# A change to a kernel

A Trainium2 kernel in raw Bass. Each change is traced through the code before it is run; then its result is given, and at the end why.

## The inputs

From the reference program:

~~~python
kernel_name = 'mk_seq_preln_d2_jaxref_r8_10a7f3'
~~~

The reference program's inputs, by name, type and shape:

~~~text
L0_attn_x: float32 [4, 512, 256]
L0_attn_Wq: float32 [256, 256]
L0_attn_Wk: float32 [256, 256]
L0_attn_Wv: float32 [256, 256]
L0_attn_Wo: float32 [256, 256]
L0_ffn_W_up: float32 [1024, 256]
L0_ffn_W_gate: float32 [1024, 256]
L0_ffn_W_down: float32 [256, 1024]
L1_attn_w_qkv: float32 [768, 256]
L1_attn_b_qkv: float32 [768]
L1_attn_w_out: float32 [256, 256]
L1_attn_b_out: float32 [256]
L1_ffn_gate_w: float32 [16, 256]
L1_ffn_gate_b: float32 [16]
L1_ffn_w1_shared: float32 [256, 176]
L1_ffn_w2_shared: float32 [176, 256]
L1_ffn_w3_shared: float32 [256, 176]
L1_ffn_w1_routed: float32 [16, 256, 176]
L1_ffn_w2_routed: float32 [16, 176, 256]
L1_ffn_w3_routed: float32 [16, 256, 176]
~~~

## The kernel

This version passes the check below. Parts that the changes do not touch are left out, as marked.

~~~python
# ... lines 1 to 4 stand in the diff
ACT = mybir.ActivationFunctionType
F32 = mybir.dt.float32
F32R = mybir.dt.float32r
BF16 = mybir.dt.bfloat16
X = mybir.AxisListType.X
P = 128
D = 256
KH = D // P
B, T = 4, 512
TJ = T // P
NTOK = B * T
# ... lines 16 to 21 left out
NE, EH = 16, 176
HID = NE * EH
TOP_K = 4
PAIR = 2 * P
NPAIRS = 1 + HID // PAIR
GROUP = 16
# ... lines 28 to 30 left out
LOGIT_PAD = 20
# ... lines 32 to 35 left out
V_BANK = 2
WO_BANK = (4, 5, 0, 1)
HALF = T // 2
ROUTER_PARTS = 7
ROUTER_PAIR = 1
LN0_AGGR = 3
LAG = 2
T_BANK, PO_BANK = 6, 7
LOGIT_BANK = PO_BANK
# ... lines 45 to 70 left out
UNITS = [x for x in ORDER if x[0] in ("score", "scoreT")]
TURNS = [x for x in ORDER if x[0].startswith("turn")]
TURN_READS = {"turn_k": 2, "turn_q": 1, "turn_shifted_q": 1, "turn_out": 1}
N_TURN_READS = sum(TURN_READS[k] for k, _, _ in TURNS)
# ... lines 75 to 84 stand in the diff
def unit_slot(unit):
    return UNITS.index(unit) % 3
def load_expert_step(sp, wstage, u, slot, w1, w3, w2, done):
# ... lines 88 to 95 stand in the diff
        def sem(name):
            return ctx.enter_context(nc.semaphore(name))
        ps = ctx.enter_context(nc.psum_tensor("ps", [P, 8, 512], F32))
        wq0 = sb("wq0", [P, 2, KH, 3 * D], F32R)
        wo0s = sb("wo0s", [P, 2, KH, D], F32R)
        wq1 = sb("wq1", [P, 2, KH, 3 * D], F32R)
        wo1s = sb("wo1s", [P, 2, KH, D], F32R)
        gws = sb("gws", [P, 2, KH, NE], F32R)
        tup = sb("tup", [P, KH, FF], F32R)
        tgate = sb("tgate", [P, KH, FF], F32R)
        tdown = sb("tdown", [P, FM, D], F32R)
# ... lines 107 to 111 left out
        tnhalf = sb("tnhalf", [P, 3])
        tsgd = sb("tsgd", [P, 1])
# ... lines 114 to 121 stand in the diff
        epsc = sb("epsc", [P, TJ])
        halfc = sb("halfc", [P, TJ])
        xin = sb("xin", [P, TJ, D])
        xres = sb("xres", [P, TJ, D])
        xn = sb("xn", [P, TJ, D])
        xt = sb("xt", [P, 2, KH, T], F32R)
        xt0 = sb("xt0", [P, 2, KH, T], F32R)
        vh = sb("vh", [P, TJ, NH, 32])
        ka = sb("ka", [P, 4, T], F32R)
        kb = sb("kb", [P, 4, T], F32R)
# ... lines 132 to 138 stand in the diff
        vareps = sb("vareps", [P, 2, TJ])
        rstd = sb("rstd", [P, 2, TJ])
        negm = sb("negm", [P, 2, TJ, 2])
        zinv = sb("zinv", [P, TJ, 4])
        nm1 = sb("nm1", [P, TJ])
# ... lines 144 to 160 stand in the diff
        ptr = big[:, 4096:8192].rearrange("p (l m t) -> p l m t", l=2, m=TJ)
        q1 = qv[:, 0:2 * T].rearrange("p (a t) -> p a t", a=2)
# ... lines 163 to 167 left out
        def by_tokens(bank):
            return ps[:, bank].rearrange("p (k t) -> p k t", k=KH)
# ... lines 170 to 172 left out
        split = sem("split")
# ... lines 174 to 236 left out
        out1_psum = sem("out1_psum")
        bias_added = sem("bias_added")
# ... lines 239 to 253 stand in the diff
        def staged(n):
            rows, cols = loads[n].shape
            c = rows // P
            return stage[:, n % 2, 0:c * cols].rearrange("p (c n) -> p c n", c=c)
# ... lines 258 to 260 left out
        def _(sp):
            def load_weights(n):
                sp.dma_start(staged(n), loads[n].rearrange("(c p) n -> p c n", p=P)).then_inc(
                    w_loaded[n % 2], 16)
            sp.dma_start(xin[:], x[0:T, :].rearrange("(j p) n -> p j n", p=P)).then_inc(x_loaded, 16)
            load_weights(0)
            load_weights(1)
            sp.dma_start(bqk[:], bqk1).then_inc(bias_loaded, 16)
            sp.dma_start(bv[:], bv1).then_inc(bias_loaded, 16)
            sp.dma_start(bo[:], bo1.to_broadcast([P, D])).then_inc(bias_loaded, 16)
            sp.dma_start(gb[:], gate_b.to_broadcast([P, NE])).then_inc(bias_loaded, 16)
            sp.wait_ge(qkv0_split, 2)
            load_weights(2)
            for n in range(3, len(loads)):
                sp.wait_ge(split_end, n - 2)
                load_weights(n)
            def batch(b, more):
                x3_rows = x3_d[bass.ts(b, T), :].rearrange("(j p) n -> p j n", p=P)
                if more:
                    x_rows = x[bass.ts(b + 1, T), :].rearrange("(j p) n -> p j n", p=P)
                    sp.wait_ge(x1_ready, b * TJ + TJ)
                    sp.dma_start(xin[:], x_rows).then_inc(x_loaded, 16)
                sp.wait_ge(x3_ready, b * TJ + TJ)
                sp.dma_start(x3_rows, xres[:]).then_inc(x3_stored, 16)
            with sp.Fori(0, B - 1) as b:
                batch(b, True)
# ... lines 287 to 294 stand in the diff
            def rstd_of(count, k):
                for g in range(2):
                    tiles = slice(2 * g, 2 * g + 2)
                    pool.wait_ge(aggr_done[k], TJ * count - 2 + 2 * g)
                    pool.tensor_tensor(vareps[:, k, tiles], mv[:, k, tiles, 1], epsc[:, tiles], ALU.add)\
# ... lines 300 to 303 left out
            pool.memset(ident[:], 0.0).then_inc(const_zero, 1)
# ... lines 305 to 310 left out
            for m in (ident, identb):
                pool.affine_select(out=m[:], in_=m[:], compare_op=ALU.not_equal, fill=1.0, base=0,
                                   pattern=[[-1, P]], channel_multiplier=1).then_inc(consts, 1)
            pool.affine_select(out=mask_q[:], in_=mask_q[:], compare_op=ALU.is_ge, fill=NEG, base=0,
                               pattern=[[-1, P]], channel_multiplier=1).then_inc(consts, 1)
            pool.affine_select(out=mask_k[:], in_=mask_k[:], compare_op=ALU.is_ge, fill=NEG, base=0,
                               pattern=[[1, P]], channel_multiplier=-1).then_inc(consts, 1)
# ... lines 318 to 358 left out
            def rest(b, more):
# ... lines 360 to 369 left out
                pool.tensor_tensor(xres[:], xres[:], bo[:].rearrange("p (a n) -> p a n", a=1).to_broadcast([P, TJ, D]),
                                   ALU.add).then_inc(bias_added, 1)
                if more:
                    pool.wait_ge(ctx_psum, b * 2 + 2)
                    pool.tensor_tensor(pfence[:], epsc[:, 0:1], epsc[:, 0:1], ALU.add)
# ... lines 375 to 377 left out
            prepare_weights()
            pool.wait_ge(bias_loaded, 64)
# ... lines 380 to 385 stand in the diff
                dve.bn_stats(stats[:, k, j], src[:, j]).then_inc(stats_done[k], 1)
            def aggregate(count, k, tiles):
                dve.wait_ge(stats_done[k], TJ * count - TJ + tiles[-1] + 1)
                dve.memset(fence[:], 0.0)
                for j in tiles:
                    dve.bn_aggr(mv[:, k, j], stats[:, k, j]).then_inc(aggr_done[k], 1)
            def normalised(count, k, src):
                for j in range(TJ):
                    if j % 2 == 0:
                        dve.wait_ge(rstd_done[k], 2 * count - 1 + j // 2)
                    dve.tensor_scalar(xn[:, j], src[:, j], mv[:, k, j, 0:1], rstd[:, k, j:j + 1],
                                      ALU.subtract, ALU.mult).then_inc(xn_ready[k], 1)
# ... lines 398 to 424 left out
            def attention(b, first):
                for event in ORDER:
# ... lines 427 to 434 left out
                    elif kind == "score":
# ... lines 436 to 438 left out
                        dve.tensor_reduce(negm[:, p % 2, u], ps[:, 2 * s:2 * s + 2, 0:P * (u + 1)], X, ALU.max,
                                          negate=True).then_inc(max_done, 1)
                        if u == TJ - 1:
# ... lines 442 to 445 left out
                            dve.tensor_tensor(qkt[:, :, 2 * p:2 * p + 2, AUX + 1], negm[:, p % 2],
                                              aux.bitcast(F32), ALU.subtract).then_inc(m_ready, 1)
                        if first and (p, u) in TERNARY_AT:
                            k = TERNARY_AT.index((p, u))
                            w = (tup, tgate, tdown)[k]
                            dve.wait_ge(below_done, k + 1)
                            dve.scalar_tensor_tensor(w[:, :, :].rearrange("p c n -> p (c n)"), stage[:, (UP + k) % 2],
# ... lines 453 to 459 stand in the diff
                        rows = ps[:, T_BANK].rearrange("p (j h c) -> p j h c", j=TJ, h=4)
                        dve.reciprocal(zinv[:], rows[:, :, :, HD]).then_inc(zinv_done, 1)
                        dve.wait_ge(zinv_done, b * 4 + g + 1)
                        dve.tensor_tensor(xn[:, :, 4 * HD * g:4 * HD * (g + 1)].rearrange("p j (h c) -> p j h c", h=4),
                                          rows[:, :, :, 0:HD],
                                          zinv[:].rearrange("p j (h a) -> p j h a", a=1).to_broadcast([P, TJ, 4, HD]),
                                          ALU.mult).then_inc(turn_read, 1)
# ... lines 467 to 471 left out
                for j in range(TJ):
                    dve.wait_ge(attn_psum, b * TJ + j + 1)
                    dve.tensor_tensor(xres[:, j], ps[:, WO_BANK[j], 0:D], xin[:, j], ALU.add).then_inc(x1_ready, 1)
                    if j:
                        tile_statistics(b, 1, j - 1, x1_ready)
            def feed_forward(b, more):
                for m in range(FM):
# ... lines 479 to 483 left out
                    dve.tensor_tensor(hid[:, r], ps[:, 2 * r + 1], gated[:, r], ALU.mult).then_inc(hid_done, 1)
# ... lines 485 to 502 left out
            def second_attention(b):
# ... lines 504 to 531 left out
                for g in range(2):
                    for c in range(2):
                        dve.wait_ge(pt1_hi, b * 4 + 2 * g + c + 1)
                        at = (slice(None), slice(2 * c, 2 * c + 2), slice(HALF * g, HALF * (g + 1)))
                        dve.tensor_tensor(ptr[:, 1][at], by_tokens(4 + 2 * g + c), ptr[:, 0][at].bitcast(F32),
                                          ALU.subtract).then_inc(pt1_lo, 1)
                for g in range(2):
                    dve.wait_ge(ctx_hi, b * 4 + 2 * g + 2)
                    for kh in range(KH):
                        dve.scalar_tensor_tensor(xt[:, 1, kh, HALF * g:HALF * (g + 1)], by_tokens(g)[:, kh],
                                                 bv[:, kh:kh + 1], xt[:, 0, kh, HALF * g:HALF * (g + 1)].bitcast(F32),
                                                 ALU.add, ALU.subtract).then_inc(ctx_lo, 1)
                for j in range(TJ):
# ... lines 545 to 547 left out
                    dve.tensor_tensor(xres[:, j], ps[:, 4 + j, 0:D], xres[:, j], ALU.add).then_inc(x3_ready, 1)
                    if j:
                        tile_statistics(b, 3, j - 1, x3_ready)
# ... lines 551 to 592 stand in the diff
                for g in range(2):
                    low_tokens(b, XT_LN1, g)
# ... lines 595 to 616 left out
            dve.tensor_tensor(wq0[:, 1], staged(0), wq0[:, 0].bitcast(F32), ALU.subtract).then_inc(qkv0_split, 1)
# ... lines 618 to 621 left out
            dve.wait_ge(bias_loaded, 64)
            with dve.Fori(0, B - 1) as b:
# ... lines 624 to 631 stand in the diff
                act.wait_ge(xt_psum, b * 2 * NXT + 2 * t + kh + 1)
                act.activation(xt[:, 0, kh], ps[:, XT_BANK[t] + kh], ACT.Copy).then_inc(xt_hi, 1)
            def high_tokens(b, t, g):
                at = slice(HALF * g, HALF * (g + 1))
                act.wait_ge(xt_psum, b * 2 * NXT + 2 * t + g + 1)
                act.activation(xt[:, 0, :, at], by_tokens(XT_BANK[t] + g), ACT.Copy).then_inc(xt_hi, 1)
            def high_halves0(b):
                for g in range(2):
                    at = slice(HALF * g, HALF * (g + 1))
                    act.wait_ge(xt0_psum, b * 2 + g + 1)
                    act.activation(xt0[:, 0, :, at], by_tokens(XT0_BANK + g), ACT.Copy).then_inc(xt0_hi, 1)
            def high_heads(b):
                for j in range(TJ):
                    act.wait_ge(qk_psum, b * TJ + j + 1)
                    bank = ps[:, j].rearrange("p (h a c) -> p h a c", h=2 * NH, a=1)
                    act.activation(qkt[:, j, 0:NH, 0:AUX].rearrange("p h (a c) -> p h a c", c=HD)[:, :, 0:3:2],
                                   bank[:, 0:NH].to_broadcast([P, NH, 2, HD]), ACT.Copy).then_inc(qk_hi, 1)
                    act.activation(qkt[:, j, NH:2 * NH, 0:AUX].rearrange("p h (a c) -> p h a c", c=HD)[:, :, 0:2],
                                   bank[:, NH:2 * NH].to_broadcast([P, NH, 2, HD]), ACT.Copy).then_inc(qk_hi, 1)
            def copy_values0(b):
                for g in range(2):
                    act.wait_ge(v_psum, b * 2 + g + 1)
                    act.activation(vh[:, 2 * g:2 * g + 2, :, 0:HD],
# ... lines 655 to 666 stand in the diff
                for event in ORDER:
                    kind, p, u = event
                    if kind in ("turn_k", "turn_q", "turn_shifted_q"):
                        if kind == "turn_k":
# ... lines 671 to 673 left out
                        elif kind == "turn_q":
# ... lines 675 to 682 left out
                        rows = P // 2 if kind == "turn_k" else P
                        act.activation(to, ps[0:rows, T_BANK], ACT.Copy).then_inc(turn_read, 1)
# ... lines 685 to 768 left out
            def keep_norm3(b):
                act.wait_ge(xt_lo, b * 2 * NXT + 2 * NXT)
                act.dma_start(xt4[:, bass.ts(b, 2 * KH)].bitcast(F32), xt[:].rearrange("p l k t -> p (l k) t").bitcast(F32))\
                    .then_inc(kept, 16)
                act.wait_ge(logits_psum, b + 1)
                act.activation(elog[0:NE], ps[0:NE, LOGIT_BANK], ACT.Exp, scale=-1.0).then_inc(elog_done, 1)
            loaded(act, 0)
            act.activation(wq0[:, 0], staged(0), ACT.Copy).then_inc(qkv0_split, 1)
# ... lines 777 to 780 left out
            act.wait_ge(bias_loaded, 64)
            with act.Fori(0, B - 1) as b:
# ... lines 783 to 790 stand in the diff
                for j in range(TJ):
                    mm = pe.transpose(ps[:, bank + kh, P * j:P * (j + 1)], src[:, j, P * kh:P * (kh + 1)], ident[:])
                mm.then_inc(xt_psum, 1)
            def turn_norm(bank, done, ready, count):
                for j in range(TJ):
                    pe.wait_ge(ready, count + j + 1)
                    for kh in range(KH):
                        mm = pe.transpose(by_tokens(bank + j // 2)[:, kh, P * (j % 2):P * (j % 2 + 1)],
                                          xn[:, j, P * kh:P * (kh + 1)], ident[:])
                    if j % 2:
                        mm.then_inc(done, 1)
            def halves_ready(b, t):
                for kh in range(KH):
                    pe.wait_ge(xt_lo, b * 2 * NXT + 2 * t + kh + 1)
            def product(out, left, right, start=True, stop=True):
                terms = [(l, r, kh) for kh in range(KH) for l, r in ((0, 0), (1, 0), (0, 1))]
                for n, (l, r, kh) in enumerate(terms):
                    mm = pe.matmul(out, left(l, kh), right(r, kh), start=start and n == 0,
# ... lines 809 to 826 left out
            def turn_probs(b):
                pe.wait_ge(probs_ready, b + 1)
                for j in range(TJ):
                    mm = pe.transpose(ps[0:NE, PO_BANK, P * j:P * (j + 1)], probs[:, j], ident[:])
                mm.then_inc(probt_psum, 1)
            def turn_norm3(b):
                turn_norm(XT_BANK[XT_LN3], xt_psum, xn_ready[1], b * 12 + 2 * TJ)
            def attention(b, first):
# ... lines 835 to 838 left out
                for event in ORDER:
# ... lines 840 to 856 left out
                    elif kind in ("score", "scoreT"):
# ... lines 858 to 867 left out
                        for h, keys in enumerate((ka, kb)):
                            if kind == "score":
# ... lines 870 to 872 left out
                                mm = pe.matmul(ps[:, 2 * s + h, d:d + P], identb[:], mask_q[:],
                                               start=False, stop=True)
                            else:
# ... lines 876 to 878 left out
                                mm = pe.matmul(ps[:, 2 * s + h, 0:P], identb[:], mask_k[:],
                                               start=False, stop=True)
                        mm.then_inc(scored if kind == "score" else scored_t, 1)
                    elif kind == "value":
# ... lines 883 to 885 left out
                        if n == 0 and not first:
                            pe.wait_ge(route, (b - 1) * N_ROUTE + 1)
                        if p % 2 == 0 and u == 0 and p:
                            pe.wait_ge(out_copied, b * 4 + p // 2)
                        for h in range(2):
                            at = 32 * (2 * (p % 2) + h)
                            mm = pe.matmul(ps[at:at + 32, PO_BANK, P * u:T], vh[:, u, 2 * p + h],
# ... lines 893 to 899 stand in the diff
                        pe.wait_ge(turn_read, b * N_TURN_READS + turn_reads(("turn_out", 1, 0)))
                        turn_half(XT_BANK[XT_Z], 0, xn)
                if not first:
                    turn_probs(b - 1)
# ... lines 904 to 906 left out
                for kh in range(KH):
                    pe.wait_ge(xt_lo, b * 2 * NXT + 2 * XT_Z + kh + 1)
                    for j in range(TJ):
                        for l, r in ((0, 0), (1, 0), (0, 1)):
                            mm = pe.matmul(ps[:, WO_BANK[j], 0:D], x_tile(j)(l, kh), wo0s[:, r, kh],
                                           start=kh == 0 and l == 0 and r == 0, stop=kh == 1 and r == 1)
                        if kh == 1:
                            mm.then_inc(attn_psum, 1)
                if not first:
                    pe.wait_ge(probt_ready, b)
# ... lines 917 to 943 left out
            def second_attention(b, more):
# ... lines 945 to 957 left out
                for j in range(TJ):
                    product(ps[:, j], lambda part, kh: qk1[:, part, kh, P * j:P * (j + 1)],
                            lambda part, kh: qk1[:, part, 2 + kh]).then_inc(s1_psum, 1)
                values(2)
                values(3)
                for j in range(TJ):
# ... lines 964 to 966 left out
                    for i in range(TJ):
                        mm = pe.transpose(by_tokens(4 + 2 * (j // 2) + i // 2)[:, i % 2, P * (j % 2):P * (j % 2 + 1)],
                                          p1[:, j, P * i:P * (i + 1)], ident[:])
                    mm.then_inc(pt1_psum, 1)
                for g in range(2):
                    pe.wait_ge(pt1_lo, b * TJ + 2 * g + 2)
                    for hh in range(KH):
                        at = slice(HALF * g, HALF * (g + 1))
                        for i in range(TJ):
                            for l, r in ((0, 0), (1, 0), (0, 1)):
                                mm = pe.matmul(by_tokens(g)[:, hh], v1[:, l, i, P * hh:P * (hh + 1)], ptr[:, r, i, at],
                                               start=i == 0 and l == 0 and r == 0, stop=i == TJ - 1 and r == 1)
                        if hh == KH - 1:
                            mm.then_inc(ctx_psum, 1)
                pe.wait_ge(split_end, 3)
                for j in range(TJ):
# ... lines 983 to 989 stand in the diff
                    .then_inc(logits_psum, 1)
            def turn_logits(b):
                pe.wait_ge(elog_done, b + 1)
                for j in range(TJ):
                    mm = pe.transpose(ps[:, LOGIT_BANK, P * j:P * (j + 1)], elog[:, P * j:P * (j + 1)], ident[:])
                mm.then_inc(logits_turned, 1)
            def rest(b, more):
# ... lines 997 to 1002 left out
                if more:
# ... lines 1004 to 1010 stand in the diff
            pe.wait_ge(qkv0_split, 2)
# ... lines 1012 to 1016 left out
            with pe.Fori(0, B - 1) as b:
# ... lines 1018 to 1044 stand in the diff
        w_hi = sem("e_w_hi")
        w_lo = sem("e_w_lo")
# ... lines 1047 to 1053 left out
        y_used = sem("y_used")
        half_psum = sem("half_psum")
        acc_zeroed = sem("acc_zeroed")
        acc_done = sem("acc_done")
# ... lines 1058 to 1061 left out
        SUM_BANKS = ((6, 7), (2, 5))
# ... lines 1063 to 1071 left out
        def _(sp):
            def load_routing(u, slot):
                for s in range(2):
                    at = (2 * u + s - 2) * (P // GROUP)
                    rows = routing_d[bass.ds(at, P // GROUP), :].rearrange("(g a) n -> g a n", a=1)
                    sp.dma_start(routing[:, slot, s], rows.to_broadcast([P // GROUP, GROUP, NTOK]))\
                        .then_inc(routing_loaded[slot], 16)
            def load(u, slot):
                sp.wait_ge(y_ready, NU * (u - 1))
                load_expert_step(sp, wstage, u, slot, w1, w3, w2, w_loaded[slot])
                load_routing(u, slot)
            sp.wait_ge(kept, 32 * B)
            load_routing(1, 1)
            sp.dma_start(x3[:], x3_d.rearrange("(j p) n -> p j n", p=P)).then_inc(x3_loaded, 16)
            with sp.Fori(1, LOOPS + 1) as k:
                load(2 * k, 0)
                load(2 * k + 1, 1)
            for c in range(B):
                sp.wait_ge(summed, c + 1)
                sp.dma_start(out[bass.ts(c, T), :].rearrange("(j p) n -> p j n", p=P),
                             x3[:, TJ * c:TJ * (c + 1)]).then_inc(stored, 16)
# ... lines 1093 to 1107 stand in the diff
                    pool.wait_ge(y_hi, NU * u + n + 1)
                    pool.tensor_tensor(ys[:, n % 4, 1], y[:, n % 2], ys[:, n % 4, 0].bitcast(F32), ALU.subtract)\
# ... lines 1110 to 1124 stand in the diff
                    act.wait_ge(up_psum, NU * u + n + 1)
                    if shared:
                        if n >= 2:
                            act.wait_ge(y_ready, n - 1)
                        act.activation(h1[:, r], ps[:, 3 * r], ACT.Silu).then_inc(h1_copied, 1)
                    else:
                        act.activation(h1[:, r], ps[:, 3 * r], ACT.Copy).then_inc(h1_copied, 1)
# ... lines 1132 to 1137 stand in the diff
                    if n == 3 and not last:
# ... lines 1139 to 1145 stand in the diff
                step(2 * k + 2, 0, k + 1)
            step(NPAIRS - 1, 1, None, last=True)
# ... lines 1148 to 1159 stand in the diff
                    r = n % 2
                    dve.wait_ge(h1_copied, NU * u + n + 1)
                    if shared:
# ... lines 1163 to 1168 stand in the diff
                            dve.wait_ge(routing_loaded[slot], 32 * routed_round)
                        dve.wait_ge(y_lo, NU * u + n - 1)
                        dve.wait_ge(silu_done, NU * (u - 1) + n + 1)
                        tokens = bass.ts(n // 2, T)
                        dve.tensor_tensor(y[:, r], routing[:, slot, n % 2, tokens], act_h[:, r], ALU.mult)\
                            .then_inc(y_ready, 1)
                    if n % 2 and not (shared and n == 1):
                        c = n // 2 - 1
                        if c < 0:
# ... lines 1178 to 1186 stand in the diff
            step(NPAIRS - 1, 1, LOOPS + 1)
            accumulate(B * NPAIRS - 1, B - 1)
            dve.wait_ge(x3_loaded, 16)
            for c in range(B):
                dve.wait_ge(acc_turned, c + 1)
                rows = x3[:, TJ * c:TJ * (c + 1)]
                at = 3 * (c % 2)
                dve.tensor_tensor(rows, ps[:, at:at + 2].rearrange("p a (j n) -> p (a j) n", j=2), rows, ALU.add)\
                    .then_inc(summed, 1)
        @block.tensor
        def _(pe):
            def up(u, slot, n):
                r, c, s = n % 2, n // 2, n % 2
# ... lines 1200 to 1212 stand in the diff
                c, s = n // 2, n % 2
                shared = isinstance(u, int) and u == 0
# ... lines 1215 to 1223 stand in the diff
                mm.then_inc(y_used, 1)
            def step(u, slot):
# ... lines 1226 to 1231 stand in the diff
                        down(u - 1, 1 - slot, NU - 2 + n)
# ... lines 1233 to 1239 stand in the diff
                    pe.wait_ge(y_ready, NU * NPAIRS)
                if c >= 2:
                    pe.wait_ge(summed, c - 1)
                for j in range(TJ):
                    for half in range(KH):
# ... lines 1245 to 1251 stand in the diff
    routing_d = nc.dram_tensor("routing_kept", [HID // GROUP, NTOK], F32).ap()
    with ExitStack() as ctx:
        with nc.sbuf_tensor("stage", [P, 2, 2048], F32) as stage, nc.sbuf_tensor("below", [P, 2, 2048], BF16) as below, \
                nc.sbuf_tensor("absout", [P, 2048], BF16) as absout:
            pass
        xt4 = ctx.enter_context(nc.sbuf_tensor("xt4", [P, B * 2 * KH, T], F32R))
# ... lines 1258 to 1268 stand in the diff
    from concourse.bass_utils import run_bass_kernel_spmd as run
    a = {k: np.asarray(v) for k, v in inputs.items()}
    def padded(shared, axis):
        fill = [(0, 0), (0, 0)]
        fill[axis] = (0, PAIR - EH)
        return np.pad(shared, fill)
    def by_input(routed):
        return routed.transpose(1, 0, 2).reshape(D, HID)
    wqkv1, bqkv1 = a["L1_attn_w_qkv"], a["L1_attn_b_qkv"]
    arrays = {
        "x": a["L0_attn_x"].reshape(NTOK, D),
# ... lines 1280 to 1302 left out
~~~

## The check

Each version is built for the chip and then run in the instruction-level simulator with its race detector on. The run must end, and the outputs must be finite and agree with the reference within bounds. A version can fail by a data race, a semaphore race, a deadlock, NaN or inf, wrong values, a read of memory that it has not written, or a refusal by the build. The simulator fills memory that was never written with NaN and refuses most reads of bytes that still belong to an earlier tile.

## Change 1, to the kernel above

~~~diff
--- before.py
+++ after.py
@@ -1,4 +1,5 @@
 from contextlib import ExitStack
+from types import SimpleNamespace
 import concourse.bass as bass
 from concourse import mybir
 ALU = mybir.AluOpType
@@ -75,10 +76,11 @@
 TERNARY_AT = ((4, 0), (5, 3), (7, 3))
 ABS_AT = (("scoreT", 0, 0), ("scoreT", 1, 0), ("scoreT", 3, 0))
 NORM3_AT = ORDER[0]
-LOGITS_AT = ("turn_k", 1, 0)
+LOGITS_AT = ("turn_q", 0, 0)
 TURN_LOGITS_AT = ("score", 0, 1)
 Z_AT = ("value", NP - 1, TJ - 2)
 assert NORM3_AT[0] == "turn_k"
+N_ROUTE = 8 + 2 * TJ
 def turn_reads(event):
     n = TURNS.index(event)
     return sum(TURN_READS[k] for k, _, _ in TURNS[: n + 1])
@@ -88,8 +90,48 @@
     ats = [w1[:, bass.ts(u, PAIR)], w3[:, bass.ts(u, PAIR)], w2[bass.ts(u, PAIR), :]]
     for k in range(3):
         sp.dma_start(wstage[:, slot, k], ats[k].rearrange("(c p) n -> p c n", p=P)).then_inc(done, 16)
+def router(dve, r, logits, b, part):
+    at = b * N_ROUTE
+    s = r.score[:, :, 0:NE]
+    if part == 0:
+        dve.wait_ge(r.logits_turned, b + 1)
+        dve.tensor_scalar(r.prob[:], logits,
+                          1.0, None, ALU.add).then_inc(r.route, 1)
+        dve.wait_ge(r.route, at + 1)
+        dve.reciprocal(r.sigmoid[:], r.prob[:]).then_inc(r.route, 1)
+    elif part == 1:
+        dve.wait_ge(r.route, at + 2)
+        dve.tensor_tensor(s, r.sigmoid[:], r.gb[:].rearrange("p (a e) -> p a e", a=1).to_broadcast(
+            [P, TJ, NE]), ALU.add).then_inc(r.route, 1)
+    elif part == 2:
+        dve.wait_ge(r.route, at + 3)
+        dve.memset(r.fence[:], 0.0)
+        for j in range(TJ):
+            dve.max(r.top8[:, j], r.score[:, j]).then_inc(r.route, 1)
+    elif part == 3:
+        dve.wait_ge(r.route, at + 3 + TJ)
+        dve.tensor_reduce(r.topsum[:], r.top8[:, :, 0:TOP_K], X, ALU.add).then_inc(r.route, 1)
+        dve.tensor_copy(r.top4[:, :, 0:TOP_K], r.top8[:, :, 0:TOP_K]).then_inc(r.route, 1)
+    elif part == 4:
+        dve.wait_ge(r.route, at + 5 + TJ)
+        dve.reciprocal(r.topinv[:], r.topsum[:]).then_inc(r.route, 1)
+        for j in range(TJ):
+            dve.match_replace(r.others[:, j], r.top4[:, j], r.score[:, j], -3.0e38).then_inc(r.route, 1)
+    elif part == 5:
+        dve.wait_ge(r.route, at + 6 + 2 * TJ)
+        dve.tensor_tensor(r.prob[:], r.others[:, :, 0:NE], s, ALU.not_equal).then_inc(r.route, 1)
+        dve.wait_ge(r.route, at + 7 + 2 * TJ)
+        dve.tensor_tensor(r.prob[:], r.prob[:], s, ALU.mult).then_inc(r.route, 1)
+    else:
+        dve.wait_ge(r.route, at + 8 + 2 * TJ)
+        dve.tensor_tensor(r.probs[:], r.prob[:], r.topinv[:].rearrange(
+            "p (j a) -> p j a", a=1).to_broadcast([P, TJ, NE]), ALU.mult).then_inc(r.probs_ready, 1)
+def routing_rows(routing_d, b):
+    return routing_d[:, bass.ts(b, T)].rearrange("(e g) n -> e g n", e=NE)
+def routing_copies(probt):
+    return probt[:].rearrange("e (g n) -> e g n", g=1).to_broadcast([NE, EH // GROUP, T])
 def layers(nc, x, wqkv0, wo0, w_up, w_gate, w_down, wqkv1, bqk1, bv1, wo1, bo1, gate_w, gate_b,
-           w1, w3, w2, x3_d, routing_d, stage, below, absout, xt4, big, wstage, kept):
+           w1, w3, w2, x3_d, routing_d, stage, below, absout, xt4, big, wstage, w_first, kept, r):
     with ExitStack() as ctx:
         def sb(name, shape, dt=F32):
             return ctx.enter_context(nc.sbuf_tensor(name, shape, dt))
@@ -114,8 +156,6 @@
         bqk = sb("bqk", [P, 4])
         bv = sb("bv", [P, 2])
         bo = sb("bo", [P, D])
-        gb = sb("gb", [P, NE])
-        ident = sb("ident", [P, P])
         identb = sb("identb", [P, P], BF16)
         mask_q = sb("mask_q", [P, P], BF16)
         mask_k = sb("mask_k", [P, P], BF16)
@@ -132,7 +172,6 @@
         qv = sb("qv", [P, 4 * T], F32R)
         pt = sb("pt", [P, 3, 2, T])
         ot = sb("ot", [P, 2, T])
-        fence = sb("fence", [P, 1])
         pfence = sb("pfence", [P, 1])
         stats = sb("stats", [P, 2, TJ, 6])
         mv = sb("mv", [P, 2, TJ, 2])
@@ -144,17 +183,11 @@
         nm1s = sb("nm1s", [P, TJ])
         rs1 = sb("rs1", [P, TJ])
         ri1 = sb("ri1", [P, TJ])
-        elog = sb("elog", [P, T])
-        sigmoid = sb("sigmoid", [P, TJ, NE])
-        score = sb("score", [P, TJ, LOGIT_PAD])
-        top8 = sb("top8", [P, TJ, 8])
-        top4 = sb("top4", [P, TJ, 8])
-        topsum = sb("topsum", [P, TJ])
-        topinv = sb("topinv", [P, TJ])
-        others = sb("others", [P, TJ, LOGIT_PAD])
-        prob = sb("prob", [P, TJ, NE])
-        probs = sb("probs", [P, TJ, NE])
-        probt = sb("probt", [NE, T])
+        elog, score, top4, probs, probt, gb, ident, fence = \
+            r.elog, r.score, r.top4, r.probs, r.probt, r.gb, r.ident, r.fence
+        route, probs_ready, logits_turned = r.route, r.probs_ready, r.logits_turned
+        probt_psum, probt_ready = r.probt_psum, r.probt_ready
+        logits = ps[:, LOGIT_BANK].rearrange("p (j e) -> p j e", j=TJ)[:, :, 0:NE]
         qkt = big[:, :].rearrange("p (j h c) -> p j h c", j=TJ, h=2 * NH)
         hs = big[:, :].rearrange("p (l m t) -> p l m t", l=2, m=FM)
         qk1 = big[:, 0:4096].rearrange("p (l m t) -> p l m t", l=2, m=4)
@@ -239,15 +272,12 @@
         x3_ready = sem("x3_ready")
         x3_stored = sem("x3_stored")
         first_loaded = sem("first_loaded")
+        second_loaded = sem("second_loaded")
+        first_hi = sem("first_hi")
+        first_lo = sem("first_lo")
         logits_psum = sem("logits_psum")
         elog_done = sem("elog_done")
-        logits_turned = sem("logits_turned")
-        route = sem("route")
-        probs_ready = sem("probs_ready")
-        probt_psum = sem("probt_psum")
-        probt_ready = sem("probt_ready")
         N_CONSTS = 13
-        N_ROUTE = 8 + 2 * TJ
         block = ctx.enter_context(nc.Block())
         loads = [wqkv0, wo0, wqkv1, wo1, gate_w, w_up, w_gate, w_down]
         UP, DOWN = 5, 7
@@ -287,8 +317,10 @@
             batch(B - 1, False)
             sp.wait_ge(ctx_psum, 2 * B)
             load_expert_step(sp, wstage, 0, 0, w1, w3, w2, first_loaded)
-            load_expert_step(sp, wstage, 1, 1, w1, w3, w2, first_loaded)
-            sp.wait_ge(first_loaded, 96)
+            load_expert_step(sp, wstage, 1, 1, w1, w3, w2, second_loaded)
+            sp.wait_ge(first_loaded, 48)
+            sp.wait_ge(second_loaded, 48)
+            sp.wait_ge(kept, 32 * B - 16)
             sp.wait_ge(x3_stored, 16 * B)
         @block.gpsimd
         def _(pool):
@@ -380,6 +412,12 @@
             with pool.Fori(0, B - 1) as b:
                 rest(b, True)
             rest(B - 1, False)
+            pool.wait_ge(first_hi, 1)
+            pool.tensor_tensor(w_first[0][:, 1], wstage[:, 0, 0:2], w_first[0][:, 0].bitcast(F32), ALU.subtract)\
+                .then_inc(first_lo, 1)
+            pool.wait_ge(first_hi, 2)
+            pool.tensor_tensor(w_first[1][:, 1], wstage[:, 0, 2], w_first[1][:, 0].bitcast(F32), ALU.subtract)\
+                .then_inc(first_lo, 1)
         @block.vector
         def _(dve):
             def statistics(k, j, src):
@@ -453,7 +491,7 @@
                                                      thalf[:, k:k + 1], below[:, k % 2], ALU.is_gt, ALU.subtract)\
                                 .then_inc(split_end, 1)
                         if not first and p >= ROUTER_PAIR and TJ * (p - ROUTER_PAIR) + u < ROUTER_PARTS:
-                            router(b - 1, TJ * (p - ROUTER_PAIR) + u)
+                            router(dve, r, logits, b - 1, TJ * (p - ROUTER_PAIR) + u)
                     elif kind == "turn_out":
                         g = p
                         dve.wait_ge(turned, b * len(TURNS) + TURNS.index(event) + 1)
@@ -551,42 +589,6 @@
             def low_norm3(b):
                 for g in range(2):
                     low_tokens(b, XT_LN3, g)
-            def router(b, part):
-                at = b * N_ROUTE
-                s = score[:, :, 0:NE]
-                if part == 0:
-                    dve.wait_ge(logits_turned, b + 1)
-                    dve.tensor_scalar(prob[:], ps[:, LOGIT_BANK].rearrange("p (j e) -> p j e", j=TJ)[:, :, 0:NE],
-                                      1.0, None, ALU.add).then_inc(route, 1)
-                    dve.wait_ge(route, at + 1)
-                    dve.reciprocal(sigmoid[:], prob[:]).then_inc(route, 1)
-                elif part == 1:
-                    dve.wait_ge(route, at + 2)
-                    dve.tensor_tensor(s, sigmoid[:], gb[:].rearrange("p (a e) -> p a e", a=1).to_broadcast(
-                        [P, TJ, NE]), ALU.add).then_inc(route, 1)
-                elif part == 2:
-                    dve.wait_ge(route, at + 3)
-                    dve.memset(fence[:], 0.0)
-                    for j in range(TJ):
-                        dve.max(top8[:, j], score[:, j]).then_inc(route, 1)
-                elif part == 3:
-                    dve.wait_ge(route, at + 3 + TJ)
-                    dve.tensor_reduce(topsum[:], top8[:, :, 0:TOP_K], X, ALU.add).then_inc(route, 1)
-                    dve.tensor_copy(top4[:, :, 0:TOP_K], top8[:, :, 0:TOP_K]).then_inc(route, 1)
-                elif part == 4:
-                    dve.wait_ge(route, at + 5 + TJ)
-                    dve.reciprocal(topinv[:], topsum[:]).then_inc(route, 1)
-                    for j in range(TJ):
-                        dve.match_replace(others[:, j], top4[:, j], score[:, j], -3.0e38).then_inc(route, 1)
-                elif part == 5:
-                    dve.wait_ge(route, at + 6 + 2 * TJ)
-                    dve.tensor_tensor(prob[:], others[:, :, 0:NE], s, ALU.not_equal).then_inc(route, 1)
-                    dve.wait_ge(route, at + 7 + 2 * TJ)
-                    dve.tensor_tensor(prob[:], prob[:], s, ALU.mult).then_inc(route, 1)
-                else:
-                    dve.wait_ge(route, at + 8 + 2 * TJ)
-                    dve.tensor_tensor(probs[:], prob[:], topinv[:].rearrange(
-                        "p (j a) -> p j a", a=1).to_broadcast([P, TJ, NE]), ALU.mult).then_inc(probs_ready, 1)
             def rest(b, more):
                 tile_statistics(b, 1, TJ - 1, x1_ready)
                 normalised(b * 3 + 1, 1, xres)
@@ -624,8 +626,6 @@
                 rest(b, True)
                 attention(b + 1, False)
             rest(B - 1, False)
-            for part in range(ROUTER_PARTS):
-                router(B - 1, part)
         @block.scalar
         def _(act):
             def high_half(b, t, kh):
@@ -655,12 +655,10 @@
                                    ps[:, V_BANK + g].rearrange("p (j h c) -> p j h c", j=2, h=NH),
                                    ACT.Copy).then_inc(v_ready, 1)
             def keep_routing(b):
-                rows = routing_d[:, bass.ts(b, T)].rearrange("(e g) n -> e g n", e=NE)
                 act.wait_ge(probt_psum, b + 1)
                 act.activation(probt[:], ps[0:NE, PO_BANK], ACT.Copy).then_inc(probt_ready, 1)
                 act.wait_ge(probt_ready, b + 1)
-                act.dma_start(rows, probt[:].rearrange("e (g n) -> e g n", g=1).to_broadcast([NE, EH // GROUP, T]))\
-                    .then_inc(kept, 16)
+                act.dma_start(routing_rows(routing_d, b), routing_copies(probt)).then_inc(kept, 16)
             def attention(b, first):
                 if not first:
                     high_norm3(b - 1)
@@ -783,8 +781,9 @@
                 rest(b, True)
                 attention(b + 1, False)
             rest(B - 1, False)
-            act.wait_ge(kept, 32 * B - 16)
-            keep_routing(B - 1)
+            act.wait_ge(first_loaded, 48)
+            act.activation(w_first[0][:, 0], wstage[:, 0, 0:2], ACT.Copy).then_inc(first_hi, 1)
+            act.activation(w_first[1][:, 0], wstage[:, 0, 2], ACT.Copy).then_inc(first_hi, 1)
         @block.tensor
         def _(pe):
             def turn_half(bank, kh, src):
@@ -893,7 +892,7 @@
                                            pt[:, n % 3, h, 0:w], start=u == 0, stop=u == TJ - 1)
                         mm.then_inc(pv_done, 1)
                     if not first and event == LOGITS_AT:
-                        logits(b - 1)
+                        make_logits(b - 1)
                     if not first and event == TURN_LOGITS_AT:
                         turn_logits(b - 1)
                     if event == Z_AT:
@@ -983,7 +982,7 @@
                     if j % 2 == 0:
                         pe.wait_ge(ctx_lo, b * 4 + j + 2)
                     product(ps[:, 4 + j, 0:D], x_tile(j), lambda part, kh: wo1s[:, part, kh]).then_inc(out1_psum, 1)
-            def logits(b):
+            def make_logits(b):
                 halves_ready(b, XT_LN3)
                 pe.wait_ge(split_end, 4)
                 product(ps[0:NE, LOGIT_BANK], lambda part, kh: gws[:, part, kh], lambda part, kh: xt[:, part, kh])\
@@ -1004,7 +1003,7 @@
                     project(b + 1)
                 else:
                     turn_norm3(b)
-                    logits(b)
+                    make_logits(b)
                     turn_logits(b)
             pe.wait_ge(consts, 4)
             turn_norm0(0)
@@ -1018,27 +1017,25 @@
                 rest(b, True)
                 attention(b + 1, False)
             rest(B - 1, False)
-            turn_probs(B - 1)
-def experts(nc, w1, w3, w2, x3_d, routing_d, xt4, wstage, kept, out):
+def experts(nc, w1, w3, w2, x3_d, routing_d, xt4, wstage, w_first, kept, rt, out):
     with ExitStack() as ctx:
         def sb(name, shape, dt=F32):
             return ctx.enter_context(nc.sbuf_tensor(name, shape, dt))
         def sem(name):
             return ctx.enter_context(nc.semaphore(name))
         ps = ctx.enter_context(nc.psum_tensor("eps", [P, 8, 512], F32))
+        last_logits = ps[:, LOGIT_BANK].rearrange("p (j e) -> p j e", j=TJ)[:, :, 0:NE]
+        turned_probs = ps[0:NE, 2]
         routing = sb("routing", [P, 2, 2, NTOK])
         x3 = sb("x3", [P, NTOK // P, D])
         acc = sb("acc", [P, KH, NTOK])
-        ident = sb("eident", [P, P])
-        w13s = sb("w13s", [P, 2, 2, 2, KH, PAIR], F32R)
-        w2s = sb("w2s", [P, 2, 2, 2, D], F32R)
+        w13s = (w_first[0], sb("w13_odd", [P, 2, 2, KH, PAIR], F32R)[:])
+        w2s = (w_first[1], sb("w2_odd", [P, 2, 2, D], F32R)[:])
         h1 = sb("h1", [P, 2, T])
         gate = sb("gate", [P, 2, T])
         act_h = sb("act_h", [P, 2, T])
         y = sb("y", [P, 2, T])
         ys = sb("ys", [P, 4, 2, T], F32R)
-        zeroed = sem("e_zeroed")
-        ident_ready = sem("e_ident_ready")
         routing_loaded = [sem("routing_loaded_even"), sem("routing_loaded_odd")]
         x3_loaded = sem("x3_loaded")
         w_loaded = [sem("e_w_loaded_even"), sem("e_w_loaded_odd")]
@@ -1093,15 +1090,11 @@
             sp.wait_ge(stored, 16 * B)
         @block.gpsimd
         def _(pool):
-            pool.memset(ident[:], 0.0).then_inc(zeroed, 1)
-            pool.wait_ge(zeroed, 1)
-            pool.affine_select(out=ident[:], in_=ident[:], compare_op=ALU.not_equal, fill=1.0, base=0,
-                               pattern=[[-1, P]], channel_multiplier=1).then_inc(ident_ready, 1)
             def split_low(u, slot):
-                pool.wait_ge(w_hi, 2 * u + 2)
-                pool.tensor_tensor(w13s[:, slot, 1], wstage[:, slot, 0:2], w13s[:, slot, 0].bitcast(F32),
+                pool.wait_ge(w_hi, 2 * u)
+                pool.tensor_tensor(w13s[slot][:, 1], wstage[:, slot, 0:2], w13s[slot][:, 0].bitcast(F32),
                                    ALU.subtract).then_inc(w_lo, 1)
-                pool.tensor_tensor(w2s[:, slot, 1], wstage[:, slot, 2], w2s[:, slot, 0].bitcast(F32), ALU.subtract)\
+                pool.tensor_tensor(w2s[slot][:, 1], wstage[:, slot, 2], w2s[slot][:, 0].bitcast(F32), ALU.subtract)\
                     .then_inc(w_lo, 1)
             def step(u, slot):
                 for n in range(NU):
@@ -1110,15 +1103,15 @@
                         .then_inc(y_lo, 1)
                     if n == 3 and not (isinstance(u, int) and u == NPAIRS - 1):
                         split_low(u + 1, 1 - slot)
-            split_low(0, 0)
+            pool.memset(acc[:, :, bass.ts(B - 1, T)], 0.0).then_inc(acc_zeroed, 1)
             steps(pool, step)
         @block.scalar
         def _(act):
             def split(slot, round_):
                 if round_ is not None:
                     act.wait_ge(w_loaded[slot], 48 * round_)
-                act.activation(w13s[:, slot, 0], wstage[:, slot, 0:2], ACT.Copy).then_inc(w_hi, 1)
-                act.activation(w2s[:, slot, 0], wstage[:, slot, 2], ACT.Copy).then_inc(w_hi, 1)
+                act.activation(w13s[slot][:, 0], wstage[:, slot, 0:2], ACT.Copy).then_inc(w_hi, 1)
+                act.activation(w2s[slot][:, 0], wstage[:, slot, 2], ACT.Copy).then_inc(w_hi, 1)
             def step(u, slot, next_round, shared=False, last=False):
                 for n in range(NU):
                     r = n % 2
@@ -1132,6 +1125,11 @@
                         act.wait_ge(gate_done, NU * (u - 1) + n + 1)
                         act.activation(act_h[:, r], gate[:, r], ACT.Silu).then_inc(silu_done, 1)
                     act.wait_ge(y_ready, NU * u + n + 1)
+                    if shared and n == 3:
+                        act.wait_ge(rt.probt_psum, B)
+                        act.activation(rt.probt[:], turned_probs, ACT.Copy).then_inc(rt.probt_ready, 1)
+                        act.wait_ge(rt.probt_ready, B)
+                        act.dma_start(routing_rows(routing_d, B - 1), routing_copies(rt.probt)).then_inc(kept, 16)
                     if not (shared and n < 4):
                         act.wait_ge(y_used, NU * u + n - 3)
                     act.activation(ys[:, n % 4, 0], y[:, r], ACT.Copy).then_inc(y_hi, 1)
@@ -1139,7 +1137,6 @@
                         if not shared:
                             act.wait_ge(y_used, NU * u)
                         split(1 - slot, next_round)
-            split(0, None)
             step(0, 0, None, shared=True)
             with act.Fori(0, LOOPS) as k:
                 step(2 * k + 1, 1, k + 1)
@@ -1148,12 +1145,14 @@
         @block.vector
         def _(dve):
             def accumulate(c, chunk):
-                dve.wait_ge(half_psum, c + 1)
-                dve.tensor_tensor(acc[:, 0, bass.ts(chunk, T)], ps[:, SUM_BANKS[chunk % 2][0]], acc[:, 0, bass.ts(chunk, T)], ALU.add)\
-                    .then_inc(acc_done, 1)
-                dve.wait_ge(y_used, 2 * c + 2)
-                dve.tensor_tensor(acc[:, 1, bass.ts(chunk, T)], ps[:, SUM_BANKS[chunk % 2][1]], acc[:, 1, bass.ts(chunk, T)], ALU.add)\
-                    .then_inc(acc_done, 1)
+                for half, full in enumerate(((half_psum, c + 1), (y_used, 2 * c + 2))):
+                    dve.wait_ge(*full)
+                    total = acc[:, half, bass.ts(chunk, T)]
+                    sums = ps[:, SUM_BANKS[chunk % 2][half]]
+                    if isinstance(c, int) and c < B - 1:
+                        dve.tensor_copy(total, sums).then_inc(acc_done, 1)
+                    else:
+                        dve.tensor_tensor(total, sums, total, ALU.add).then_inc(acc_done, 1)
             def step(u, slot, routed_round):
                 shared = isinstance(u, int) and u == 0
                 for n in range(NU):
@@ -1163,6 +1162,9 @@
                         if n >= 2:
                             dve.wait_ge(y_lo, n - 1)
                         dve.tensor_tensor(y[:, r], ps[:, 3 * r + 1], h1[:, r], ALU.mult).then_inc(y_ready, 1)
+                        if n < 2:
+                            for part in range((0, 4)[n], (4, ROUTER_PARTS)[n]):
+                                router(dve, rt, last_logits, B - 1, part)
                     else:
                         dve.tensor_tensor(gate[:, r], ps[:, 3 * r + 1], h1[:, r], ALU.mult).then_inc(gate_done, 1)
                         if n == 0:
@@ -1178,9 +1180,8 @@
                             accumulate(B * u - 1, B - 1)
                         else:
                             accumulate(B * u + c, c)
-            dve.memset(acc[:], 0.0).then_inc(acc_zeroed, 1)
+            step(0, 0, None)
             dve.wait_ge(acc_zeroed, 1)
-            step(0, 0, None)
             with dve.Fori(0, LOOPS) as k:
                 step(2 * k + 1, 1, k + 1)
                 step(2 * k + 2, 0, k + 1)
@@ -1200,13 +1201,13 @@
                 shared = isinstance(u, int) and u == 0
                 if not (shared and n < 2):
                     pe.wait_ge(y_ready, NU * u + n - 1)
-                if n == 0:
-                    pe.wait_ge(w_hi, 2 * u + 2)
-                    pe.wait_ge(w_lo, 2 * u + 2)
+                if n == 0 and not shared:
+                    pe.wait_ge(w_hi, 2 * u)
+                    pe.wait_ge(w_lo, 2 * u)
                 for k in range(2):
                     terms = [(l, q, kh) for kh in range(KH) for l, q in ((0, 0), (1, 0), (0, 1))]
                     for i, (l, q, kh) in enumerate(terms):
-                        mm = pe.matmul(ps[:, 3 * r + k], w13s[:, slot, l, k, kh, P * s:P * (s + 1)],
+                        mm = pe.matmul(ps[:, 3 * r + k], w13s[slot][:, l, k, kh, P * s:P * (s + 1)],
                                        xt4[:, 2 * KH * c + KH * q + kh], start=i == 0, stop=i == len(terms) - 1)
                 mm.then_inc(up_psum, 1)
             def down(u, slot, n):
@@ -1215,9 +1216,13 @@
                 if s == 0 and not (shared and c < 2):
                     pe.wait_ge(acc_done, 2 * (B * u + c - 1))
                 pe.wait_ge(y_lo, NU * u + n + 1)
+                if shared and n == 0:
+                    pe.wait_ge(rt.route, (B - 1) * N_ROUTE + 1)
+                if shared and n == 2:
+                    pe.wait_ge(rt.probt_ready, B)
                 for half in range(KH):
                     for l, q in ((0, 0), (1, 0), (0, 1)):
-                        mm = pe.matmul(ps[:, SUM_BANKS[c % 2][half]], w2s[:, slot, l, s, P * half:P * (half + 1)], ys[:, n % 4, q],
+                        mm = pe.matmul(ps[:, SUM_BANKS[c % 2][half]], w2s[slot][:, l, s, P * half:P * (half + 1)], ys[:, n % 4, q],
                                        start=s == 0 and l == 0 and q == 0, stop=s == 1 and q == 1)
                     if s == 1 and half == 0:
                         mm.then_inc(half_psum, 1)
@@ -1226,6 +1231,11 @@
                 shared = isinstance(u, int) and u == 0
                 for n in range(NU):
                     up(u, slot, n)
+                    if shared and n == 3:
+                        pe.wait_ge(rt.probs_ready, B)
+                        for j in range(TJ):
+                            mm = pe.transpose(turned_probs[:, P * j:P * (j + 1)], rt.probs[:, j], rt.ident[:])
+                        mm.then_inc(rt.probt_psum, 1)
                     if n >= 2:
                         down(u, slot, n - 2)
                     elif not shared:
@@ -1233,7 +1243,6 @@
             steps(pe, step)
             down(NPAIRS - 1, 1, NU - 2)
             down(NPAIRS - 1, 1, NU - 1)
-            pe.wait_ge(ident_ready, 1)
             for c in range(B):
                 pe.wait_ge(acc_done, 2 * (B * (NPAIRS - 1) + c + 1))
                 if c == 0:
@@ -1245,7 +1254,7 @@
                         at = D * (j % 2) + P * half
                         first = T * c + P * j
                         mm = pe.transpose(ps[:, 3 * (c % 2) + j // 2, at:at + P], acc[:, half, first:first + P],
-                                          ident[:])
+                                          rt.ident[:])
                 mm.then_inc(acc_turned, 1)
 def program(nc, t, out):
     x3_d = nc.dram_tensor("x3_kept", [NTOK, D], F32).ap()
@@ -1258,11 +1267,36 @@
         with nc.sbuf_tensor("wstage", [P, 2, 3, 2, PAIR], F32) as wstage:
             pass
         big = ctx.enter_context(nc.sbuf_tensor("big", [P, 8192], F32R))
+        at = 2 * 3 * 2 * PAIR
+        w_first = (big[:, at:at + 4 * 2 * PAIR].rearrange("p (l k c n) -> p l k c n", l=2, k=2, c=2),
+                   big[:, at + 4 * 2 * PAIR:at + 6 * 2 * PAIR].rearrange("p (l c n) -> p l c n", l=2, c=2))
+        r = SimpleNamespace()
+        def sb(name, shape):
+            return ctx.enter_context(nc.sbuf_tensor(name, shape, F32))
+        r.elog = sb("elog", [P, T])
+        r.sigmoid = sb("sigmoid", [P, TJ, NE])
+        r.score = sb("score", [P, TJ, LOGIT_PAD])
+        r.top8 = sb("top8", [P, TJ, 8])
+        r.top4 = sb("top4", [P, TJ, 8])
+        r.topsum = sb("topsum", [P, TJ])
+        r.topinv = sb("topinv", [P, TJ])
+        r.others = sb("others", [P, TJ, LOGIT_PAD])
+        r.prob = sb("prob", [P, TJ, NE])
+        r.probs = sb("probs", [P, TJ, NE])
+        r.probt = sb("probt", [NE, T])
+        r.gb = sb("gb", [P, NE])
+        r.ident = sb("ident", [P, P])
+        r.fence = sb("fence", [P, 1])
+        r.route = ctx.enter_context(nc.semaphore("route"))
+        r.probs_ready = ctx.enter_context(nc.semaphore("probs_ready"))
+        r.logits_turned = ctx.enter_context(nc.semaphore("logits_turned"))
+        r.probt_psum = ctx.enter_context(nc.semaphore("probt_psum"))
+        r.probt_ready = ctx.enter_context(nc.semaphore("probt_ready"))
         kept = ctx.enter_context(nc.semaphore("kept"))
         layers(nc, t["x"], t["wqkv0"], t["wo0"], t["w_up"], t["w_gate"], t["w_down"], t["wqkv1"], t["bqk1"], t["bv1"],
                t["wo1"], t["bo1"], t["gate_w"], t["gate_b"], t["w1"], t["w3"], t["w2"], x3_d, routing_d,
-               stage, below, absout, xt4, big, wstage, kept)
-        experts(nc, t["w1"], t["w3"], t["w2"], x3_d, routing_d, xt4, wstage, kept, out)
+               stage, below, absout, xt4, big, wstage, w_first, kept, r)
+        experts(nc, t["w1"], t["w3"], t["w2"], x3_d, routing_d, xt4, wstage, w_first, kept, r, out)
 def kernel(**inputs):
     import numpy as np
     import concourse.bacc as bacc
~~~

### Trace

1. The hunks in order.
 - `LOGITS_AT` moves to `("turn_q", 0, 0)`, and `N_ROUTE` becomes global.
 - `router` becomes a module function over namespace `r`, with helpers for the routing DMA.
 - Router tensors, `gb`, `ident`, `fence` and five semaphores move out to `program`.
 - `first_loaded` splits into two semaphores; `first_hi` and `first_lo` are new.
 - SP waits for 48, 48 and `kept` 32B-16.
 - Pool and ACT split expert weights 0 into `w_first`, at the end of `layers`.
 - The last batch's router, `turn_probs` and `keep_routing` leave `layers`.
 - In `experts`, slot 0 weights are `w_first`, and the `w_hi`/`w_lo` counts drop by 2.
 - `acc` is zeroed by Pool for chunk 3 only; the others start by copy.
 - The last routing runs inside step 0, on banks 7 and 2.

2. Overlay in `big`. `wstage` has 2\*3\*2\*256 = 3072 elements and lies on `big[:, 0:3072]`. `w_first[0]` takes 2048 elements, 3072 to 5120; `w_first[1]` takes 1024, 5120 to 6144, of 8192. They are disjoint from `wstage`. The shapes `l k c n` = 2,2,2,256 and `l c n` = 2,2,256 match the old slices.

3. Does `w_first` overwrite live data of `layers`? It covers part of `qk1` (to 4096) and part of `ptr` (from 4096). The last readers of `ptr` are the matmuls that raise `ctx_psum`. SP waits `ctx_psum, 2 * B` before the loads, and ACT waits `first_loaded, 48`, the total of three DMAs, so the chain PE, SP, DMA, ACT is closed. The later output projection reads `xt` and `wo1s`. Views in lines 163 to 167 are not printed.

4. Pool waits `first_hi` 1, then 2; both increments come from ACT in FIFO order. Pool reads `wstage` slot 0, whose DMA ACT had awaited. `first_lo` has no waiter. The PE reads `w_first` only in the second block, across the end of the first. The old kernel crossed that point the same way: SP alone awaited the `wstage` DMAs that ACT then read with `split(0, None)`. How far that boundary drains Pool is not printed, so this stays a residual risk.

5. `kept`: four `keep_norm3` give 64 and three `keep_routing` give 48, so 112 = 32B-16, which SP awaits. The fourth routing DMA gives 128, awaited by SP in `experts` before `load_routing(1, 1)`. Batch 2's DMA out of `probt` is therefore complete before ACT rewrites `probt`, and the `xt4` writes are complete too.

6. Router counts: parts 0 to 5 add 2, 1, 4, 2, 5, 2 = 16 = `N_ROUTE`. The waits at+1, 2, 3, 7, 9, 14, 15, 16 match. Calls are `range(0, 4)` at n=0 and `range(4, 7)` at n=1, all seven parts. `logits_turned` reaches 4 from three attentions plus `rest(B-1)`.

7. Banks. `up` writes 0,1 and 3,4. Logits sit in bank 7 of `ps`, the same eight banks as `eps`. The first writer of bank 7 in `experts` is `down(0)`, held by `rt.route >= 49`, raised by the only router instruction that reads PSUM. Probabilities are turned into bank 2, whose next writer is `down(2)`, held by `rt.probt_ready >= 4`, raised by ACT's read. While ACT reads bank 2, PE works in 6, 7, 0 and 1. The transposes fill all 16 by 512 elements read. The `first_mm` clearing stated in the Trainium skill's PSUM page hurts nothing, since no open accumulation group lies in bank 2.

8. Can step 0 deadlock? PE order: up0, up1, up2, down0, up3, wait `probs_ready` 4, transposes, down1, up4, down2.
 - DVE does y0, parts 0-3, y1, parts 4-6. This needs only up0 and up1, which do not wait, and `h1_copied` 1 and 2.
 - ACT at n=3 waits `y_ready` 4. DVE's y3 needs `h1_copied` 4 (up3 precedes the transposes) and `y_lo` 2.
 - DVE's accumulate(0) comes after y3 and needs down1, which follows the transposes.
 - ACT then gets `probt_psum` 4 and raises `probt_ready` 4.
 - down2 needs `y_lo` 3, from `y_hi` 3, which ACT issued at n=2, before the routing copy.
 No cycle appears.

9. Weight semaphores. Step u=1: ACT's split at n=3 of step 0 makes `w_hi` 2; Pool waits 2\*1, and `w_lo` becomes 2; PE waits 2 and 2. Middle trip u=2: ACT first waits `y_used` 8, so all of step 0's reads of `w_first` are done, then `w_loaded[0]` 48. Pool waits `w_hi` 4. Last u=11: counts 22. SP reloads `wstage` slot 0 after `y_ready` 8, when the reads in `layers` are past.

10. Accumulation. u=0 calls accumulate(0..2) with integer c below 3, so copies fill chunks 0 to 2. Chunk 3 of u=0 is handled at u=1, n=1, with a register expression, so it adds onto the zeroed chunk; DVE waits `acc_zeroed` just before the loop. At u=11, c is 43 to 46 and adds, as does the final 47. Each call still gives two `acc_done`. Chunk 2's `down(4)` waits `acc_done` 2, after chunk 0 is copied. Counts hold.

11. Earlier `LOGITS_AT`. `make_logits` writes bank 7 after `halves_ready(b, XT_LN3)`, so the norm-3 transposes, including any in bank 7, have been read by ACT and DVE. The projection's bank-7 output was read by DVE before x3 and its normalisation. The previous batch's PV and routing reads precede these. Could DVE's low halves depend on a PE event between turn_q 0 and turn_k 1? DVE lines 427 to 434 and `ORDER` are not printed. The needed ACT call `high_norm3(b - 1)` heads the attention, as does PE's norm turn. No printed line makes a cycle.

12. Names and space. `score`, `top4`, `elog`, `gb` and `ident` keep their names for the initialisers. `r` inside `attention` of DVE is not reassigned in printed lines. The `logits` function calls are renamed in all printed places. `rt.ident` is filled by the first block and replaces `eident`. Experts needs about 182.5 KB per partition, below the 208 KiB usable.

13. Router leftovers. `score` padding and `top4` columns 4 to 7 keep their earlier contents, since storage is now persistent. `probs` is rewritten after PE's batch-2 transposes, in an earlier block.

14. No printed line yields a certain fault. The riskiest new access is PE's step-0 read of Pool's low half in `w_first`, closed only by the block boundary; bank 2's reuse is closed by `pe.wait_ge(rt.probt_ready, B)`. The forecast is a pass, with a race at that boundary or in unseen `ORDER` lines as the alternative.

Verdict before the run: it passes the check (chance of passing: 82 in 100).

### Result

The version read memory that it had not written, or went out of bounds.

~~~text
RuntimeError: Attempt to read data for psum tensor eps (id: 2) accessed memory that's potentially conflicting with
  - ps (line 140, 
~~~

## Why change 1 failed

Another version passed the same check. Against the failing version:

~~~diff
--- before.py
+++ after.py
@@ -131,13 +131,12 @@
 def routing_copies(probt):
     return probt[:].rearrange("e (g n) -> e g n", g=1).to_broadcast([NE, EH // GROUP, T])
 def layers(nc, x, wqkv0, wo0, w_up, w_gate, w_down, wqkv1, bqk1, bv1, wo1, bo1, gate_w, gate_b,
-           w1, w3, w2, x3_d, routing_d, stage, below, absout, xt4, big, wstage, w_first, kept, r):
+           w1, w3, w2, x3_d, routing_d, stage, below, absout, xt4, big, wstage, w_first, kept, r, ps):
     with ExitStack() as ctx:
         def sb(name, shape, dt=F32):
             return ctx.enter_context(nc.sbuf_tensor(name, shape, dt))
         def sem(name):
             return ctx.enter_context(nc.semaphore(name))
-        ps = ctx.enter_context(nc.psum_tensor("ps", [P, 8, 512], F32))
         wq0 = sb("wq0", [P, 2, KH, 3 * D], F32R)
         wo0s = sb("wo0s", [P, 2, KH, D], F32R)
         wq1 = sb("wq1", [P, 2, KH, 3 * D], F32R)
@@ -1017,13 +1016,12 @@
                 rest(b, True)
                 attention(b + 1, False)
             rest(B - 1, False)
-def experts(nc, w1, w3, w2, x3_d, routing_d, xt4, wstage, w_first, kept, rt, out):
+def experts(nc, w1, w3, w2, x3_d, routing_d, xt4, wstage, w_first, kept, rt, ps, out):
     with ExitStack() as ctx:
         def sb(name, shape, dt=F32):
             return ctx.enter_context(nc.sbuf_tensor(name, shape, dt))
         def sem(name):
             return ctx.enter_context(nc.semaphore(name))
-        ps = ctx.enter_context(nc.psum_tensor("eps", [P, 8, 512], F32))
         last_logits = ps[:, LOGIT_BANK].rearrange("p (j e) -> p j e", j=TJ)[:, :, 0:NE]
         turned_probs = ps[0:NE, 2]
         routing = sb("routing", [P, 2, 2, NTOK])
@@ -1270,6 +1268,7 @@
         at = 2 * 3 * 2 * PAIR
         w_first = (big[:, at:at + 4 * 2 * PAIR].rearrange("p (l k c n) -> p l k c n", l=2, k=2, c=2),
                    big[:, at + 4 * 2 * PAIR:at + 6 * 2 * PAIR].rearrange("p (l c n) -> p l c n", l=2, c=2))
+        ps = ctx.enter_context(nc.psum_tensor("ps", [P, 8, 512], F32))
         r = SimpleNamespace()
         def sb(name, shape):
             return ctx.enter_context(nc.sbuf_tensor(name, shape, F32))
@@ -1295,8 +1294,8 @@
         kept = ctx.enter_context(nc.semaphore("kept"))
         layers(nc, t["x"], t["wqkv0"], t["wo0"], t["w_up"], t["w_gate"], t["w_down"], t["wqkv1"], t["bqk1"], t["bv1"],
                t["wo1"], t["bo1"], t["gate_w"], t["gate_b"], t["w1"], t["w3"], t["w2"], x3_d, routing_d,
-               stage, below, absout, xt4, big, wstage, w_first, kept, r)
-        experts(nc, t["w1"], t["w3"], t["w2"], x3_d, routing_d, xt4, wstage, w_first, kept, r, out)
+               stage, below, absout, xt4, big, wstage, w_first, kept, r, ps)
+        experts(nc, t["w1"], t["w3"], t["w2"], x3_d, routing_d, xt4, wstage, w_first, kept, r, ps, out)
 def kernel(**inputs):
     import numpy as np
     import concourse.bacc as bacc
~~~

The likely read is router part 0 in step 0 of `experts`, `dve.tensor_scalar(r.prob[:], logits, ...)`. Its `logits` is `last_logits = ps[:, LOGIT_BANK]...`, a view of the tensor `eps`. `turn_logits` wrote those values through `ps`, which `layers` allocated in its own `ExitStack` and released at its end. Nothing writes bank 7 through `eps` first: `down` at n == 0 waits for `rt.route`, which that same read raises. The bytes therefore still belong to `ps`, and the message names both tensors. The rule comes from the check and the message: most reads of bytes that still belong to an earlier allocation are refused, this one among them.

The repair removes both local allocations, creates one `ps` in `program`, and passes it to both functions. It changes no bank, instruction or wait, so it satisfies the checker's ownership rule without altering the machine's work.

On a chip only the checker would object (not run). Each `[P, 8, 512]` F32 tensor takes 16 KiB per partition, all of PSUM, so both have the same banks. DVE waits `logits_turned` for B. The Trainium skill's PSUM page says nothing resets PSUM data within a process. The earlier kernel was safe because `router(B - 1, part)` ran inside `layers`, on `ps` itself.

The trace in hindsight. Step 7 went wrong. It found that logits sit in "bank 7 of `ps`, the same eight banks as `eps`", and treated equal addresses as enough. It then tested only who overwrites bank 7 next. It did not ask under which tensor the bytes were written before `last_logits` reads them, although the check states that most reads of bytes still owned by an earlier tile are refused. The printed lines showed it: `psum_tensor("ps", ...)` inside the stack of `layers`, `psum_tensor("eps", ...)` in `experts`, and `last_logits` built from the latter with no write before router part 0.

Step 12 tested names and space, but the PSUM tensor that was not lifted went unvisited. Step 14's claim of no certain fault falls with this, since the read occurs on every schedule. The Pool to PE concern of step 4 concerns lines that the repair leaves alone, and that version passed the check.

To carry over. When a change moves a consumer past the end of an allocation scope, check that every buffer it reads, PSUM included, is still read through the tensor that was written. Equal banks and a correct semaphore wait do not satisfy this checker.
